# A change to a kernel

A Trainium2 kernel in raw Bass for eight cores. Each change is traced through the code before it is run; then its result is given, and at the end why.

## The inputs

The reference program's inputs, by name, type and shape, before any split over the cores:

~~~text
x: float32 [8, 256, 256]
ctx_1024: float32 [8, 77, 256]
g_xattn: float32 [2]
g_ffn: float32 [2]
L0_xattn_Wq: float32 [256, 256]
L0_xattn_Wk: float32 [256, 256]
L0_xattn_Wv: float32 [256, 256]
L0_xattn_Wo: float32 [256, 256]
L0_ffn_w1: float32 [1024, 256]
L0_ffn_b1: float32 [1024]
L0_ffn_w2: float32 [256, 1024]
L0_ffn_b2: float32 [256]
L1_xattn_W_q: float32 [256, 256]
L1_xattn_W_kv: float32 [256, 512]
L1_xattn_W_proj: float32 [256, 256]
L1_ffn_router_w: float32 [8, 256]
L1_ffn_router_b: float32 [8]
L1_ffn_expert_w: float32 [8, 256, 256]
L1_ffn_expert_b: float32 [8, 256]
~~~

## The kernel

This version passes the check below. Parts that the changes do not touch are left out, as marked.

~~~python
from contextlib import ExitStack
import concourse.bass as bass
from concourse import mybir
import numpy as np
F32 = mybir.dt.float32
F16 = mybir.dt.float16
BF16 = mybir.dt.bfloat16
ALU = mybir.AluOpType
ACT = mybir.ActivationFunctionType
AX = mybir.AxisListType
CORES = 8
P = 128
S, D = 256, 256
T, C = S // P, D // P
KEYS = 77
H, HD = 16, 16
F = 1024
FC = F // P
E = 8
HALF = 512
STRIPES = 4
STRIPE = P // STRIPES
# ... lines 23 to 25 left out
HK = H * KEYS
PC = -(-HK // P)
VH = 3
VW = HD + 1
FIRST_HEAD = [min(P * c // KEYS, H - VH) for c in range(PC)]
# ... lines 31 to 36 stand in the diff
XCLIP = EPS * EPS
HCLIP = EPS * EPS ** 0.5
IDENT, KMASK, VMASK, RANK = 0, P, P + 2 * 8, P + 2 * 8 + PC * VH
CTX = RANK + E
WK0 = CTX + C * KEYS
PACK_A = WK0 + C * D
class Attention:
    def __init__(self, sb, sem, layer, t, banks, x_in, before=None):
        n = f"a{layer}t{t}_"
        self.layer, self.t, self.banks, self.x_in = layer, t, banks, x_in
        self.score_bank = (2, 3, 0, 1) if t == 0 else (0, 1, 2, 3)
# ... lines 48 to 51 left out
        self.centred = sb(n + "centred", [P, D])
        self.xT = sb(n + "xT", [P, C, P])
# ... lines 54 to 60 stand in the diff
        self.x_out = sb(n + "x_out", [P, D])
        n = f"a{t}_"
        self.s_stats = before.s_stats if before else sem(n + "stats_steps")
        self.s_rstd = before.s_rstd if before else sem(n + "rstd_ready")
        self.s_xT_psum = before.s_xT_psum if before else sem(n + "xT_psum")
        self.s_xT = before.s_xT if before else sem(n + "xT_ready")
        self.s_q_psum = before.s_q_psum if before else sem(n + "q_psum")
        self.s_qT = before.s_qT if before else sem(n + "qT_ready")
        self.s_scores = before.s_scores if before else sem(n + "scores_psum")
        self.s_max = before.s_max if before else sem(n + "max_ready")
# ... lines 71 to 78 stand in the diff
        self.s_headsT = before.s_headsT if before else sem(n + "headsT_ready")
        self.s_out_psum = before.s_out_psum if before else sem(n + "out_psum")
        self.s_x_out = before.s_x_out if before else sem(n + "x_out_ready")
    def nth(self, n, steps=1):
        return self.layer * steps + n
    def bank(self, g):
        return self.banks[self.score_bank[g]]
class FeedForward:
    def __init__(self, sb, sem, t, banks):
        n = f"f{t}_"
        self.t, self.banks = t, banks
# ... lines 90 to 94 left out
        self.absmax = sb(n + "absmax", [P, 1])
# ... lines 96 to 101 stand in the diff
        self.sumsq = sb(n + "sumsq", [P, 2])
# ... lines 103 to 115 left out
        self.s_xm = sem(n + "xm_ready")
# ... lines 117 to 123 stand in the diff
        self.s_undo = sem(n + "undo_steps")
# ... lines 125 to 134 left out
        self.t, self.banks, self.spare = t, banks, spare
# ... lines 136 to 140 left out
        self.xT = sb(n + "xT", [P, C, P])
# ... lines 142 to 159 left out
        self.s_router = sem(n + "router_psum")
# ... lines 161 to 170 left out
def flamingo_kernel(nc, x, pack_a, wq0, wv0, wo0, w1, w2, layer1, experts, g_xattn, g_ffn, b1, b2,
                    router_w, router_b, expert_b, out):
    ctx = ExitStack()
    with ctx:
        def sb(n, shape, dt=F32):
            return ctx.enter_context(nc.sbuf_tensor(n, shape, dt))
        def sem(n):
            return ctx.enter_context(nc.semaphore(n))
        psum = [ctx.enter_context(nc.psum_tensor(f"bank{t}", [P, STRIPES, HALF], F32)) for t in range(T)]
        banks = [[psum[t][:, i, :] for i in range(STRIPES)] for t in range(T)]
        x_in = [sb(f"x_in{t}", [P, D]) for t in range(T)]
        first = sb("first", [P, PACK_A])
        ident = first[:, IDENT:IDENT + P]
        key_mask = [first[:, KMASK + 8 * n:KMASK + 8 * (n + 1)] for n in range(2)]
        value_mask = first[:, VMASK:VMASK + PC * VH]
# ... lines 186 to 194 left out
        wo = [wo0_sb, layer1_sb[:, 3, :, :]]
# ... lines 196 to 202 stand in the diff
        eb_sb = sb("eb_sb", [E, D])
        ones = sb("ones", [P, P])
        warm = sb("warm", [P, 64], BF16)
        pick = sb("pick", [KEYS, 3 * KEYS], F16)
        v_parts = sb("v_parts", [KEYS, 2, D], F16)
        minus_half = sb("minus_half", [P, 1])
        minus_magic = sb("minus_magic", [P, 1])
        seen = sb("seen", [P, 1])
# ... lines 211 to 217 stand in the diff
        w12_t = sb("w12_t", [P, 2, FC * D], BF16)
        w1t = w12_t[:, 0, :].rearrange("p (c f) -> p c f", c=C)
        w2t = w12_t[:, 1, :].rearrange("p (f d) -> p f d", f=FC)
        ew_high = sb("ew_high", [P, C, E, D], F16)
        ew_low = sb("ew_low", [P, C, E, D], F16)
        A0 = [Attention(sb, sem, 0, t, banks[t], x_in[t]) for t in range(T)]
        all_scores = [psum[t][:, :, 0:C * SK].rearrange("p g (o n) -> p g o n", o=C) for t in range(T)]
        FF = [FeedForward(sb, sem, t, banks[t]) for t in range(T)]
        A1 = [Attention(sb, sem, 1, t, banks[t], FF[t].x_out, A0[t]) for t in range(T)]
        EX = [Experts(sb, sem, t, banks[t], banks[0][2 + t]) for t in range(T)]
        s_x = [sem(f"x_loaded{t}") for t in range(T)]
        (s_first, s_wq0, s_wv0, s_wo0, s_w1, s_w2, s_layer1, s_ew0, s_ew1, s_gates_in, s_small) = (
# ... lines 230 to 236 stand in the diff
        s_k = [sem(f"k_blocks_ready{n}") for n in range(2)]
        s_v_psum = [sem(f"v_rows_psum{n}") for n in range(2)]
        s_v = [sem(f"v_blocks_ready{n}") for n in range(2)]
        s_v_ones = sem("v_ones_ready")
# ... lines 241 to 243 left out
        s_v_high = [sem(f"v_high{n}") for n in range(2)]
        s_v_low = [sem(f"v_low{n}") for n in range(2)]
        s_abs = [sem(f"abs_summed{n + 1}") for n in range(2)]
        s_abs_psum = [sem(f"abs_psum{n + 1}") for n in range(2)]
        s_mean = [sem(f"weight_mean_steps{n + 1}") for n in range(2)]
# ... lines 249 to 251 left out
        s_v1_copy = sem("values1_copied")
# ... lines 253 to 256 left out
        PIECES = abs_sum.shape[2]
# ... lines 258 to 262 left out
        def _(sp):
            sp.dma_start(x_in[0][:, :], x[0:P, :]).then_inc(s_x[0], 16)
            sp.dma_start(first[:, :], pack_a).then_inc(s_first, 16)
            sp.dma_start(x_in[1][:, :], x[P:S, :]).then_inc(s_x[1], 16)
            sp.dma_start(wq0_sb[:, :, :].rearrange("p c n -> p (c n)"), wq0).then_inc(s_wq0, 16)
            sp.dma_start(wv0_sb[:, :, :].rearrange("p c n -> p (c n)"), wv0).then_inc(s_wv0, 16)
            sp.dma_start(w12[:, 0, :], w1).then_inc(s_w1, 16)
            sp.dma_start(gates[:, 0:2], g_xattn.partition_broadcast(P)).then_inc(s_gates_in, 16)
            sp.dma_start(gates[:, 2:4], g_ffn.partition_broadcast(P)).then_inc(s_gates_in, 16)
# ... lines 272 to 278 stand in the diff
            sp.dma_start(eb_sb[:, :], expert_b).then_inc(s_small, 16)
            for c, done in enumerate((s_ew0, s_ew1)):
                sp.dma_start(ew[:, c, :, :].rearrange("p e n -> p (e n)"), experts[c]).then_inc(done, 16)
            for t in range(T):
                sp.wait_ge(EX[t].s_acc, E + 1)
                sp.dma_start(out[t * P:(t + 1) * P, :], EX[t].acc[0][:, :]).then_inc(EX[t].s_out, 16)
# ... lines 285 to 287 left out
        def _(pe):
            def keys(n, dst):
                pe.wait_ge((s_first, s_layer1)[n], 16)
                for o in range(C):
                    for k in range(C):
                        mm = pe.matmul(dst[o], wk[n][:, k, o * P:(o + 1) * P], ctx1[:, k, :],
                                       start=(k == 0), stop=(k == C - 1))
                    mm.then_inc(s_k_psum[n], 1)
            def values(n, dst):
                pe.wait_ge((s_wv0, s_layer1)[n], 16)
# ... lines 298 to 312 stand in the diff
                    mm = pe.transpose(dst[:, c * P:(c + 1) * P], src[:, c * P:(c + 1) * P], ident)
                mm.then_inc(done, 1)
            def query_turn(a):
                pe.wait_ge(a.s_stats, a.nth(3, 4))
                turn(a.centred, a.banks[0], a.s_xT_psum)
            def query(a):
                pe.wait_ge((s_wq0, s_layer1)[a.layer], 16)
                pe.wait_ge(a.s_xT, a.nth(1))
                for o in range(C):
                    for k in range(C):
                        mm = pe.matmul(a.banks[1][:, o * P:(o + 1) * P], wq[a.layer][:, k, o * P:(o + 1) * P],
                                       a.xT[:, k, :], start=(k == 0), stop=(k == C - 1))
                mm.then_inc(a.s_q_psum, 1)
            def scores(a):
# ... lines 327 to 335 stand in the diff
                        pe.matmul(all_scores[a.t][:, g, o, :], a.qT[rows, o, :],
                                  k_blocks[a.layer][rows, o, :, :].rearrange("p h k -> p (h k)"),
                                  start=True, stop=True, tile_position=(g * STRIPE, 0)).then_inc(a.s_scores, 1)
            def probs_turn(a):
                for b in range(3):
                    chunks = range(4 * b, min(4 * b + 4, PC))
                    last_row = min(P * (chunks[-1] + 1), HK) - 1
                    pe.wait_ge(s_fixed, 6)
                    pe.wait_ge(a.s_shifted, a.nth(C, C))
                    pe.wait_ge(a.s_probs, a.nth(last_row // OK + 1, C))
# ... lines 346 to 367 stand in the diff
            def attn_out(a):
                pe.wait_ge((s_wo0, s_layer1)[a.layer], 16)
                pe.wait_ge(a.s_headsT, a.nth(1))
                for c in range(C):
                    mm = pe.matmul(a.bank(1)[:, 0:D], a.headsT[:, c, :], wo[a.layer][:, c, :],
                                   start=(c == 0), stop=(c == C - 1))
                mm.then_inc(a.s_out_psum, 1)
# ... lines 375 to 392 stand in the diff
                    for n in range(4):
                        at = half * HALF + n * P
                        mm = pe.transpose(f.banks[half][:, n * P:(n + 1) * P], f.hm[:, at:at + P], ident)
                    mm.then_inc(f.s_hmT_psum, 1)
            def ff_out(f):
                pe.wait_ge(s_tern[1], PIECES)
                for c in range(FC):
# ... lines 400 to 403 left out
                    mm = pe.matmul(f.banks[2][:, 0:D], f.hqT[:, c, :], w2t[:, c, :], start=(c == 0), stop=(c == FC - 1))
                mm.then_inc(f.s_y_psum, 1)
            def expert_turn(e):
# ... lines 407 to 417 stand in the diff
            def bias(e):
                pe.wait_ge(e.s_mixT, 1)
                pe.wait_ge(s_small, SMALL)
                pe.matmul(e.banks[1][:, 0:D], e.mixT[:, :], eb_sb[:, :], start=True, stop=True).then_inc(e.s_bias_psum, 1)
            def expert_pair(e, g):
# ... lines 423 to 426 left out
                dst = e.pair_bank(g)
                for n, (xs, ws) in enumerate(((e.xT_high, ew_high), (e.xT_high, ew_low), (e.xT_low, ew_high))):
# ... lines 429 to 435 left out
                    for c in range(C):
                        mm = pe.matmul(dst[:, :], xs[:, c, :], ws[:, c, 2 * g:2 * g + 2, :].rearrange("p e o -> p (e o)"),
                                       start=(n == 0 and c == 0), stop=(n == 2 and c == C - 1))
                mm.then_inc(e.s_pair, 1)
            def keep_warm(n, bank):
                for _ in range(n):
                    pe.matmul(bank[0:64, :], warm[:, :], warm[:, :].unsqueeze(1).to_broadcast([P, HALF // 64, 64]),
                              start=True, stop=True)
            pe.wait_ge(s_fixed, 1)
            keep_warm(13, banks[1][1])
            pe.wait_ge(s_first, 16)
# ... lines 447 to 511 stand in the diff
            expert_pair(EX[0], 0)
# ... lines 513 to 519 left out
            expert_pair(EX[1], 0)
# ... lines 521 to 527 stand in the diff
        def _(act):
            def copy(dst, src, **more):
                return nc.scalar.activation(dst, src, ACT.Copy, **more)
            def turned(a):
                act.wait_ge(a.s_xT_psum, a.nth(1))
                copy(a.xT[:, :, :].rearrange("p c s -> p (c s)"), a.banks[0][:, 0:D]).then_inc(a.s_xT, 1)
# ... lines 534 to 541 left out
            def picks():
                act.wait_ge(s_first, 16)
                for n in range(3):
                    copy(pick[:, n * KEYS:(n + 1) * KEYS], ident[0:KEYS, 0:KEYS]).then_inc(s_pick, 1)
# ... lines 546 to 548 left out
            def soft(a, g):
                if g == 0:
                    act.wait_ge(a.s_rstd, a.nth(1))
# ... lines 552 to 562 stand in the diff
            def value_high(n, src):
                act.wait_ge(s_v_nat[n], 1)
                copy(v_parts[:, 0, :], src[0:KEYS, 0:D]).then_inc(s_v_high[n], 1)
# ... lines 566 to 570 left out
            def ternary(n, i):
                act.wait_ge(s_fixed, 4)
                act.wait_ge(s_round[n], i + 1)
                nc.scalar.activation(piece(w12_t, n, i), piece(w12_r, n, i), ACT.Sign,
                                     bias=minus_magic[:, 0:1]).then_inc(s_tern[n], 1)
# ... lines 576 to 592 stand in the diff
                nc.scalar.activation(w12[:, 0, f.t * F + half * HALF:f.t * F + (half + 1) * HALF], f.hid[:, at], ACT.Square,
                                     accum_out=f.sumsq[:, half:half + 1]).then_inc(f.s_gel, 1)
            def hidden_turned(f):
                act.wait_ge(f.s_hmT_psum, 1)
                copy(f.hqT[:, 0:4, :].rearrange("p c s -> p (c s)"), f.banks[0][:, :], bias=-MAGIC).then_inc(f.s_hqT_act, 1)
# ... lines 598 to 622 left out
            gate_tanh()
# ... lines 624 to 656 stand in the diff
            expert_high(1)
            gelu(FF[1], 0)
# ... lines 659 to 665 stand in the diff
            query(A1[0])
# ... lines 667 to 669 left out
            query(A1[1])
# ... lines 671 to 684 stand in the diff
            router(EX[0])
# ... lines 686 to 692 left out
        def _(dve):
# ... lines 694 to 700 left out
            def key_blocks(src):
                for o in range(C):
# ... lines 703 to 713 stand in the diff
            def norm(a):
                statistics(a.x_in[:, :], a, a.nth(0, 4))
                V.tensor_scalar(a.centred[:, :], a.x_in[:, :], a.mean_var[:, 0:1], None, ALU.subtract).then_inc(a.s_stats, 1)
                V.tensor_scalar(a.var_eps[:, :], a.mean_var[:, 1:2], EPS, None, ALU.add).then_inc(a.s_stats, 1)
# ... lines 718 to 723 left out
            def row_max(a, o):
                dve.wait_ge(a.s_scores, a.nth(C * STRIPES, C * STRIPES))
                V.tensor_reduce(a.row_max[:, 8 * o:8 * (o + 1)].rearrange("p (g h) -> p g h", h=SH), got(a, o),
                                AX.X, ALU.max).then_inc(a.s_max, 1)
            def shift(a, o):
                dve.wait_ge(a.s_max, a.nth(o + 1, C))
# ... lines 730 to 738 stand in the diff
                V.reciprocal(a.den_inv[:, :], got[:, :, HD]).then_inc(a.s_heads, 1)
                dve.wait_ge(a.s_heads, a.nth(1, 2))
                V.tensor_tensor(a.heads[:, :].rearrange("p (h d) -> p h d", h=H), got[:, :, 0:HD],
                                a.den_inv[:, :].unsqueeze(2).to_broadcast([P, H, HD]), ALU.mult).then_inc(a.s_heads, 1)
            def attn_out(a):
                dve.wait_ge(a.s_out_psum, a.nth(1))
# ... lines 745 to 747 left out
            def weight_mean(n, src):
                dve.wait_ge(s_abs_psum[n], 1)
                at = slice(n, n + 1)
                V.tensor_reduce(w_sum[:, at], src, AX.X, ALU.add).then_inc(s_mean[n], 1)
                dve.wait_ge(s_mean[n], 1)
                V.tensor_scalar(w_mean[:, at], w_sum[:, at], 1.0 / (F * D), EPS, ALU.mult, ALU.max).then_inc(s_mean[n], 1)
                dve.wait_ge(s_mean[n], 2)
                V.reciprocal(w_inv[:, at], w_mean[:, at]).then_inc(s_mean[n], 1)
                if n == 0:
                    V.tensor_copy(w_deq[:, at], w_mean[:, at]).then_inc(s_mean[n], 1)
                else:
                    dve.wait_ge(s_gate, 1)
                    V.tensor_scalar(w_deq[:, at], w_mean[:, at], gates[:, 2:3], None, ALU.mult).then_inc(s_mean[n], 1)
# ... lines 761 to 765 left out
            def ff_step(f):
# ... lines 767 to 771 left out
                V.reciprocal(f.step_inv[:, :], f.step[:, :]).then_inc(f.s_scale, 1)
            def ff_round(f):
                dve.wait_ge(f.s_scale, 3)
                V.tensor_scalar(f.xm[:, :], f.centred[:, :], f.step_inv[:, 0:1], MAGIC, ALU.mult, ALU.add).then_inc(f.s_xm, 1)
            def ff_undo(f):
                dve.wait_ge(s_mean[0], 4)
# ... lines 778 to 791 stand in the diff
                                apply_absolute_value=True).then_inc(f.s_hscale, 1)
            def hidden_step(f, half):
                dve.wait_ge(f.s_hscale, half * 2 + 1)
                if half == 0:
                    V.tensor_scalar(f.hstep[:, 0:1], f.hmax[:, 0:1], HCLIP, 1.0 / LEVELS, ALU.max, ALU.mult).then_inc(f.s_hscale, 1)
# ... lines 797 to 801 left out
            def hidden_round(f):
                dve.wait_ge(f.s_hscale, 5)
                for half in range(2):
                    at = slice(half * HALF, (half + 1) * HALF)
                    V.tensor_scalar(f.hm[:, at], f.hid[:, at], f.hstep_inv[:, 0:1], MAGIC, ALU.mult, ALU.add).then_inc(f.s_hm, 1)
            def hidden_norm(f):
                dve.wait_ge(f.s_gel, 4)
                V.tensor_scalar(f.hsum[:, :], f.sumsq[:, 0:1], f.sumsq[:, 1:2], F * EPS, ALU.add, ALU.add).then_inc(f.s_hsum, 1)
            def hidden_undo(f):
# ... lines 811 to 817 stand in the diff
                dve.wait_ge(f.s_hmT_psum, 2)
                V.tensor_scalar(f.hqT[:, 4:8, :].rearrange("p c s -> p (c s)"), f.banks[1][:, :], -MAGIC, None,
# ... lines 820 to 826 stand in the diff
            def expert_stats(e):
                dve.wait_ge(A1[e.t].s_x_out, A1[e.t].nth(1))
                statistics(A1[e.t].x_out[:, :], e)
                V.tensor_scalar(e.var_eps[:, :], e.mean_var[:, 1:2], EPS, None, ALU.add).then_inc(e.s_stats, 1)
# ... lines 831 to 858 left out
            def add_expert(e, n):
# ... lines 860 to 865 left out
                before = e.acc[(step - 1) % 2] if step else A1[e.t].x_out
# ... lines 867 to 879 left out
            dve.wait_ge(s_first, 16)
# ... lines 881 to 884 left out
            row_max(A0[0], 0)
# ... lines 886 to 907 stand in the diff
            ff_step(FF[0])
            attn_out(A0[1])
            ff_round(FF[0])
# ... lines 911 to 918 stand in the diff
            hidden_step(FF[0], 0)
# ... lines 920 to 929 stand in the diff
            hidden_max(FF[1], 1)
# ... lines 931 to 944 left out
            shift(A1[0], 0)
# ... lines 946 to 956 stand in the diff
            heads(A1[1])
# ... lines 958 to 985 left out
        def _(pool):
# ... lines 987 to 1010 left out
            def weight_round(n, i):
                pool.wait_ge(s_mean[n], 3)
                G.tensor_scalar(piece(w12_r, n, i), piece(w12, n, i), w_inv[:, n:n + 1], MAGIC, ALU.mult,
                                ALU.add).then_inc(s_round[n], 1)
            def key_blocks():
                pool.wait_ge(s_pair_mask, 2)
                pool.wait_ge(s_k1_copy, 1)
# ... lines 1018 to 1026 stand in the diff
                root(a.rstd, a.var_eps, a.s_stats, a.nth(4, 4), a.s_rstd)
            gate_b2()
# ... lines 1029 to 1042 left out
            root(FF[0].hnorm, FF[0].hsum, FF[0].s_hsum, 1, FF[0].s_norm)
            key_blocks()
# ... lines 1045 to 1051 stand in the diff
            expert_low(2)
            expert_scale(3)
# ... lines 1054 to 1071 left out
        for row in range(P):
            cst[row, KMASK + 8 * n + row // HD] = SCALES[n]
    for c in range(PC):
        for row in range(P):
# ... lines 1076 to 1097 left out
    for core in range(CORES):
# ... lines 1099 to 1108 left out
~~~

## The check

Each version is built for the chip and then run in the instruction-level simulator with its race detector on. The run must end, and the outputs must be finite and agree with the reference within bounds. A version can fail by a data race, a semaphore race, a deadlock, NaN or inf, wrong values, a read of memory that it has not written, or a refusal by the build. The simulator fills memory that was never written with NaN and refuses most reads of bytes that still belong to an earlier tile. The race detector takes semaphore waits and drains, with what follows from them, as order. Queue order serves between TensorE's matmuls and transposes, except in the row-tile case below; on another engine it does not order a compute instruction's write after an earlier compute instruction's read, whatever the distance. It also counts as data races, when nothing orders them, two engines on one PSUM bank and 32-partition quadrant, reads included; two matmuls from different row tiles of one tiling mode into one bank and quadrant; and two Pool instructions in which different Q7 cores both read or both write the same 16 partitions, the cores being counted from each operand's start partition. A wait on an engine's compute instruction covers its earlier compute instructions. Most reads of SBUF or PSUM bytes last written under another tensor's name are refused, padding included.

## Change 1, to the kernel above

~~~diff
--- before.py
+++ after.py
@@ -31,6 +31,7 @@
 EPS = 1e-5
 MAGIC = 12582912.0
 WSCALE = 1024.0
+PSCALE = 16384.0
 WARM_UP = 8
 SCALES = (HD ** -0.5, 1.0 / HD ** -0.5)
 LEVELS = 127.0
@@ -54,7 +55,7 @@
         self.qT = sb(n + "qT", [P, C, P])
         self.row_max = sb(n + "row_max", [P, H])
         self.probs = before.probs if before else sb(n + "probs", [P, PC * P])
-        self.probsT = before.probsT if before else sb(n + "probsT", [P, PC, P])
+        self.probsT = before.probsT if before else sb(n + "probsT", [P, 2, PC, P], F16)
         self.den_inv = sb(n + "den_inv", [P, H])
         self.heads = sb(n + "heads", [P, D])
         self.headsT = sb(n + "headsT", [P, C, P])
@@ -71,8 +72,8 @@
         self.s_shifted = before.s_shifted if before else sem(n + "shifted_ready")
         self.s_probs = before.s_probs if before else sem(n + "probs_ready")
         self.s_probsT_psum = before.s_probsT_psum if before else sem(n + "probsT_psum")
-        self.s_probsT_act = before.s_probsT_act if before else sem(n + "probsT_by_act")
-        self.s_probsT_dve = before.s_probsT_dve if before else sem(n + "probsT_by_dve")
+        self.s_probsT_high = before.s_probsT_high if before else sem(n + "probsT_high_ready")
+        self.s_probsT_low = before.s_probsT_low if before else sem(n + "probsT_low_ready")
         self.s_heads_psum = before.s_heads_psum if before else sem(n + "heads_psum")
         self.s_heads = before.s_heads if before else sem(n + "heads_steps")
         self.s_headsT_psum = before.s_headsT_psum if before else sem(n + "headsT_psum")
@@ -96,6 +97,7 @@
         self.step = sb(n + "step", [P, 1])
         self.step_inv = sb(n + "step_inv", [P, 1])
         self.undo = sb(n + "undo", [P, 2])
+        self.undo_invT = sb(n + "undo_invT", [STRIPE + 1, P])
         self.xm = sb(n + "xm", [P, D])
         self.xqT = sb(n + "xqT", [P, C, P], BF16)
         self.hid = sb(n + "hid", [P, F])
@@ -117,7 +119,6 @@
         self.s_xmT_psum = sem(n + "xmT_psum")
         self.s_xqT = sem(n + "xqT_ready")
         self.s_h_psum = sem(n + "h_psum")
-        self.s_hid = sem(n + "hid_ready")
         self.s_gel = sem(n + "gelus_and_squares")
         self.s_hsum = sem(n + "hsum_ready")
         self.s_hscale = sem(n + "hscale_steps")
@@ -196,7 +197,7 @@
         w12 = sb("w12", [P, 2, FC * D])
         ew = sb("ew", [P, C, E, D])
         gates = sb("gates", [P, 4])
-        b1_sb = sb("b1_sb", [P, F])
+        b1_rows = sb("b1_rows", [STRIPE + 1, HALF])
         b2_sb = sb("b2_sb", [P, D])
         rw_sb = sb("rw_sb", [P, C, E])
         rb_sb = sb("rb_sb", [1, E])
@@ -211,7 +212,7 @@
         table = sb("table", [P, 3])
         pair_mask = sb("pair_mask", [P, 2, SH])
         k_blocks = [sb(f"k_blocks{n}", [P, C, SH, KEYS]) for n in range(2)]
-        v_blocks = [sb(f"v_blocks{n}", [P, PC, VH, VW]) for n in range(2)]
+        v_blocks = [sb(f"v_blocks{n}", [P, 2, PC, VH, VW], F16) for n in range(2)]
         abs_sum = sb("abs_sum", [P, 2, 4])
         w_sum, w_mean, w_inv, w_deq = (sb(n, [P, 2]) for n in ("w_sum", "w_mean", "w_inv", "w_deq"))
         w12_r = sb("w12_r", [P, 2, FC * D])
@@ -230,7 +231,7 @@
             sem(n) for n in ("first_loaded", "wq0_loaded", "wv0_loaded", "wo0_loaded", "w1_loaded", "w2_loaded",
                              "layer1_loaded", "experts_loaded0", "experts_loaded1", "gates_loaded",
                              "small_loaded"))
-        SMALL = 5 * 16
+        SMALL = 6 * 16
         s_fixed = sem("fixed_ready")
         s_gate = sem("gates_ready")
         s_k_psum = [sem(f"k_psum{n}") for n in range(2)]
@@ -272,7 +273,9 @@
             sp.dma_start(wo0_sb[:, :, :].rearrange("p c n -> p (c n)"), wo0).then_inc(s_wo0, 16)
             sp.dma_start(w12[:, 1, :], w2).then_inc(s_w2, 16)
             sp.dma_start(layer1_sb[:, :, :, :].rearrange("p w c n -> p (w c n)"), layer1).then_inc(s_layer1, 16)
-            sp.dma_start(b1_sb[:, :], b1.partition_broadcast(P)).then_inc(s_small, 16)
+            for half in range(2):
+                sp.dma_start(b1_rows[half * STRIPE:half * STRIPE + 1, :],
+                             b1[half * HALF:(half + 1) * HALF].rearrange("(a f) -> a f", a=1)).then_inc(s_small, 16)
             sp.dma_start(b2_sb[:, :], b2.partition_broadcast(P)).then_inc(s_small, 16)
             sp.dma_start(rw_sb[:, :, :].rearrange("p c e -> p (c e)"), router_w).then_inc(s_small, 16)
             sp.dma_start(rb_sb[:, :], router_b.rearrange("(a e) -> a e", a=1)).then_inc(s_small, 16)
@@ -298,15 +301,14 @@
                 for k in range(C):
                     mm = pe.matmul(dst[0:KEYS, 0:D], ctx1[:, k, :], wv[n][:, k, :], start=(k == 0), stop=(k == C - 1))
                 mm.then_inc(s_v_nat[n], 1)
-            def value_rows(n, dst):
+            def value_rows(n, half, dst):
                 pe.wait_ge(s_pick, 3)
-                pe.wait_ge(s_v_low[n], 1)
+                pe.wait_ge((s_v_high, s_v_low)[half][n], 1)
                 for c in range(PC):
                     at = P * c % KEYS
                     h = FIRST_HEAD[c]
-                    for half in range(2):
-                        mm = pe.matmul(dst[:, c * VH * HD:(c + 1) * VH * HD], pick[:, at:at + P],
-                                       v_parts[:, half, h * HD:(h + VH) * HD], start=(half == 0), stop=(half == 1))
+                    mm = pe.matmul(dst[:, c * VH * HD:(c + 1) * VH * HD], pick[:, at:at + P],
+                                   v_parts[:, half, h * HD:(h + VH) * HD], start=True, stop=True)
                 mm.then_inc(s_v_psum[n], 1)
             def turn(src, dst, done):
                 for c in range(C):
@@ -327,9 +329,9 @@
                 pe.wait_ge(a.s_qT, a.nth(1))
                 pe.wait_ge(s_k[a.layer], C)
                 if a.layer == 0 and a.t == 1:
-                    pe.wait_ge(s_v[0], 1)
-                if a.layer == 1 and a.t == 0:
-                    pe.wait_ge(s_v1_copy, 1)
+                    pe.wait_ge(s_v[0], 2)
+                if a.layer == 1:
+                    pe.wait_ge(s_v1_copy, 2)
                 for o in range(C):
                     for g in range(STRIPES):
                         rows = slice(g * STRIPE, (g + 1) * STRIPE)
@@ -346,22 +348,22 @@
                     for n, c in enumerate(chunks):
                         mm = pe.transpose(a.bank(b)[:, n * P:(n + 1) * P], a.probs[:, c * P:(c + 1) * P], ident)
                     mm.then_inc(a.s_probsT_psum, 1)
-            def weigh(a, chunks=range(PC)):
-                pe.wait_ge(s_v[a.layer], 1)
-                pe.wait_ge(s_v_ones, 2)
-                for c in chunks:
-                    if c == 0:
-                        pe.wait_ge(a.s_probsT_act, a.nth(1, 2))
-                    if c == 4:
-                        pe.wait_ge(a.s_probsT_dve, a.nth(1))
-                    if c == 8:
-                        pe.wait_ge(a.s_probsT_act, a.nth(2, 2))
-                    h = FIRST_HEAD[c]
-                    mm = pe.matmul(a.bank(3)[:, h * VW:(h + VH) * VW], a.probsT[:, c, :],
-                                   v_blocks[a.layer][:, c, :, :].rearrange("p h w -> p (h w)"),
-                                   start=(c == 0), stop=(c == PC - 1), skip_group_check=True)
-                    if c == PC - 1:
-                        mm.then_inc(a.s_heads_psum, 1)
+            def weigh(a, b):
+                if b == 0:
+                    pe.wait_ge(s_v[a.layer], 2)
+                    pe.wait_ge(s_v_ones, 4)
+                chunks = range(4 * b, min(4 * b + 4, PC))
+                for part, parts_of_v in ((0, (0, 1)), (1, (0,))):
+                    pe.wait_ge((a.s_probsT_high, a.s_probsT_low)[part], a.nth(b + 1, 3))
+                    for c in chunks:
+                        h = FIRST_HEAD[c]
+                        for v in parts_of_v:
+                            mm = pe.matmul(a.bank(3)[:, h * VW:(h + VH) * VW], a.probsT[:, part, c, :],
+                                           v_blocks[a.layer][:, v, c, :, :].rearrange("p h w -> p (h w)"),
+                                           start=(c == 0 and part == 0 and v == 0), stop=(c == PC - 1 and part == 1),
+                                           skip_group_check=True)
+                if b == 2:
+                    mm.then_inc(a.s_heads_psum, 1)
             def heads_turn(a):
                 pe.wait_ge(a.s_heads, a.nth(2, 2))
                 turn(a.heads, a.bank(0), a.s_headsT_psum)
@@ -375,18 +377,32 @@
             def weight_sum(n, dst):
                 pe.wait_ge(s_fixed, 3)
                 pe.wait_ge(s_abs[n], PIECES)
+                if n == 0:
+                    pe.wait_ge(A0[0].s_probsT_low, 3)
+                else:
+                    pe.wait_ge(s_mean[0], 1)
                 pe.matmul(dst, ones[:, :], abs_sum[:, n, :], start=True, stop=True).then_inc(s_abs_psum[n], 1)
             def ff_turn(f):
                 pe.wait_ge(f.s_xm, 1)
+                if f.t == 0:
+                    pe.wait_ge(s_mean[1], 1)
                 turn(f.xm, f.banks[0], f.s_xmT_psum)
+            def undo_turn(f):
+                pe.wait_ge(f.s_undo, 2)
+                pe.transpose(f.banks[2][0:STRIPE + 1, 0:P], f.undo[:, 1:2].to_broadcast([P, STRIPE + 1]),
+                             ident).then_inc(f.s_xmT_psum, 1)
             def hidden(f):
-                pe.wait_ge(f.s_xqT, 1)
+                pe.wait_ge(f.s_xqT, 2)
                 pe.wait_ge(s_tern[0], PIECES)
                 for half in range(2):
                     for k in range(C):
-                        mm = pe.matmul(f.banks[1 + half][:, :], f.xqT[:, k, :], w1t[:, k, half * HALF:(half + 1) * HALF],
-                                       start=(k == 0), stop=(k == C - 1))
-                    mm.then_inc(f.s_h_psum, 1)
+                        pe.matmul(f.banks[1 + half][:, :], f.xqT[:, k, :], w1t[:, k, half * HALF:(half + 1) * HALF],
+                                  start=(k == 0), stop=False)
+                pe.wait_ge(s_small, SMALL)
+                for half in range(2):
+                    row = slice(half * STRIPE, half * STRIPE + 1)
+                    pe.matmul(f.banks[1 + half][:, :], f.undo_invT[row, :], b1_rows[row, :], start=False, stop=True,
+                              tile_position=(half * STRIPE, 0)).then_inc(f.s_h_psum, 1)
             def hidden_turn(f):
                 for half in range(2):
                     pe.wait_ge(f.s_hm, half + 1)
@@ -407,11 +423,12 @@
                 pe.wait_ge(e.s_stats, 4)
                 turn(e.xn, e.banks[0], e.s_xT_psum)
             def router(e):
+                pe.wait_ge(s_small, SMALL)
+                pe.matmul(e.banks[1][:, 0:E], ones[0:1, :], rb_sb[:, :], start=True, stop=False)
                 pe.wait_ge(e.s_xT, 1)
-                pe.wait_ge(s_small, SMALL)
                 for c in range(C):
-                    pe.matmul(e.banks[1][:, 0:E], e.xT[:, c, :], rw_sb[:, c, :], start=(c == 0), stop=False)
-                pe.matmul(e.banks[1][:, 0:E], ones[0:1, :], rb_sb[:, :], start=False, stop=True).then_inc(e.s_router, 1)
+                    mm = pe.matmul(e.banks[1][:, 0:E], e.xT[:, c, :], rw_sb[:, c, :], start=False, stop=(c == C - 1))
+                mm.then_inc(e.s_router, 1)
             def mix_turn(e):
                 pe.wait_ge(e.s_route, 8)
                 pe.transpose(e.banks[1][0:E, 0:P], e.mix[:, :], ident).then_inc(e.s_mixT_psum, 1)
@@ -447,65 +464,60 @@
             query_turn(A0[0])
             keys(0, [banks[1][2 + o][:, 0:KEYS] for o in range(C)])
             query(A0[0])
-            keep_warm(1, banks[1][1])
             query_turn(A0[1])
-            keep_warm(1, banks[1][1])
             scores(A0[0])
             values(0, banks[1][3])
             query(A0[1])
-            value_rows(0, banks[1][2])
+            value_rows(0, 0, banks[1][2])
+            value_rows(0, 1, banks[1][3])
             scores(A0[1])
             probs_turn(A0[0])
-            keep_warm(1, banks[0][1])
-            weight_sum(0, A0[0].bank(3)[:, H * VW:H * VW + PIECES])
-            pe.wait_ge(s_mean[0], 1)
-            weigh(A0[0])
+            weigh(A0[0], 0)
+            weigh(A0[0], 1)
+            weigh(A0[0], 2)
             probs_turn(A0[1])
-            weight_sum(1, banks[0][A0[0].score_bank[2]][:, D:D + PIECES])
             heads_turn(A0[0])
-            weigh(A0[1])
-            pe.wait_ge(s_mean[1], 1)
+            weigh(A0[1], 0)
+            weigh(A0[1], 1)
+            weigh(A0[1], 2)
+            weight_sum(0, banks[0][0][:, D:D + PIECES])
+            weight_sum(1, banks[0][0][:, D:D + PIECES])
             attn_out(A0[0])
             heads_turn(A0[1])
-            keep_warm(1, banks[0][1])
             attn_out(A0[1])
             pe.wait_ge(A0[0].s_x_out, 1)
             keys(1, [banks[0][3][:, o * KEYS:(o + 1) * KEYS] for o in range(C)])
             ff_turn(FF[0])
+            undo_turn(FF[0])
             hidden(FF[0])
             values(1, banks[1][3][:, 0:D])
             ff_turn(FF[1])
+            undo_turn(FF[1])
             hidden(FF[1])
-            keep_warm(3, banks[0][1])
             hidden_turn(FF[0])
-            keep_warm(1, banks[1][3])
             ff_out(FF[0])
-            keep_warm(3, banks[1][3])
             pe.wait_ge(s_k1_copy, 1)
-            value_rows(1, banks[0][3])
-            keep_warm(1, banks[1][3])
+            value_rows(1, 0, banks[0][3])
+            value_rows(1, 1, banks[1][3])
             hidden_turn(FF[1])
-            keep_warm(1, banks[1][3])
             query_turn(A1[0])
             ff_out(FF[1])
             query(A1[0])
-            keep_warm(3, banks[1][3])
             scores(A1[0])
             query_turn(A1[1])
             query(A1[1])
-            keep_warm(3, banks[1][3])
             scores(A1[1])
             probs_turn(A1[0])
-            weigh(A1[0], range(4))
-            weigh(A1[0], range(4, PC))
-            keep_warm(1, banks[0][0])
+            weigh(A1[0], 0)
+            weigh(A1[0], 1)
+            weigh(A1[0], 2)
             probs_turn(A1[1])
             heads_turn(A1[0])
             attn_out(A1[0])
-            weigh(A1[1])
-            keep_warm(2, banks[0][0])
+            weigh(A1[1], 0)
+            weigh(A1[1], 1)
+            weigh(A1[1], 2)
             expert_turn(EX[0])
-            keep_warm(1, banks[1][2])
             heads_turn(A1[1])
             router(EX[0])
             attn_out(A1[1])
@@ -521,7 +533,6 @@
             expert_pair(EX[1], 1)
             mix_turn(EX[1])
             expert_pair(EX[1], 2)
-            keep_warm(1, banks[0][0])
             bias(EX[1])
             expert_pair(EX[1], 3)
         @block.scalar
@@ -552,11 +563,11 @@
                 act.wait_ge(a.s_shifted, a.nth(g + 1, C))
                 nc.scalar.activation(a.probs[:, g * OK:(g + 1) * OK], a.probs[:, g * OK:(g + 1) * OK], ACT.Exp,
                                      scale=a.rstd[:, 0:1]).then_inc(a.s_probs, 1)
-            def probs_turned(a, b):
+            def probs_high(a, b):
                 act.wait_ge(a.s_probsT_psum, a.nth(b + 1, 3))
                 n = min(4, PC - 4 * b)
-                copy(a.probsT[:, 4 * b:4 * b + n, :].rearrange("p c s -> p (c s)"),
-                     a.bank(b)[:, 0:n * P]).then_inc(a.s_probsT_act, 1)
+                copy(a.probsT[:, 0, 4 * b:4 * b + n, :].rearrange("p c s -> p (c s)"),
+                     a.bank(b)[:, 0:n * P], scale=PSCALE).then_inc(a.s_probsT_high, 1)
             def heads_turned(a):
                 act.wait_ge(a.s_headsT_psum, a.nth(1))
                 copy(a.headsT[:, :, :].rearrange("p c s -> p (c s)"), a.bank(0)[:, 0:D]).then_inc(a.s_headsT, 1)
@@ -576,17 +587,22 @@
             def key_copy():
                 act.wait_ge(s_k_psum[1], C)
                 copy(keys1, banks[0][3][:, 0:C * KEYS]).then_inc(s_k1_copy, 1)
-            def value_copy():
-                act.wait_ge(s_v_psum[1], 1)
-                copy(v_blocks[1][:, :, :, 0:HD].rearrange("p c h d -> p (c h) d"),
-                     banks[0][3][:, 0:PC * VH * HD].rearrange("p (c d) -> p c d", d=HD)).then_inc(s_v1_copy, 1)
+            def value_copy(half):
+                act.wait_ge(s_v_psum[1], half + 1)
+                copy(v_blocks[1][:, half, :, :, 0:HD].rearrange("p c h d -> p (c h) d"),
+                     banks[half][3][:, 0:PC * VH * HD].rearrange("p (c d) -> p c d", d=HD)).then_inc(s_v1_copy, 1)
             def ff_turned(f):
                 act.wait_ge(f.s_xmT_psum, 1)
                 copy(f.xqT[:, :, :].rearrange("p c s -> p (c s)"), f.banks[0][:, 0:D], bias=-MAGIC).then_inc(f.s_xqT, 1)
+            def undo_turned(f):
+                act.wait_ge(f.s_xmT_psum, 2)
+                copy(f.undo_invT[:, :], f.banks[2][0:STRIPE + 1, 0:P]).then_inc(f.s_xqT, 1)
             def gelu(f, half):
-                act.wait_ge(f.s_hid, half + 1)
+                act.wait_ge(f.s_h_psum, half + 1)
+                act.wait_ge(f.s_undo, 1)
                 at = slice(half * HALF, (half + 1) * HALF)
-                nc.scalar.activation(f.hid[:, at], f.hid[:, at], ACT.Gelu).then_inc(f.s_gel, 1)
+                nc.scalar.activation(f.hid[:, at], f.banks[1 + half][:, :], ACT.Gelu,
+                                     scale=f.undo[:, 0:1]).then_inc(f.s_gel, 1)
             def square(f, half):
                 act.wait_ge(f.s_gel, half + 1)
                 at = slice(half * HALF, (half + 1) * HALF)
@@ -624,33 +640,37 @@
             soft(A0[0], 1)
             weight_abs(0, 2)
             weight_abs(0, 3)
-            probs_turned(A0[0], 0)
-            probs_turned(A0[0], 2)
+            probs_high(A0[0], 0)
+            probs_high(A0[0], 1)
+            probs_high(A0[0], 2)
             soft(A0[1], 0)
             weight_abs(1, 0)
             weight_abs(1, 1)
             soft(A0[1], 1)
             weight_abs(1, 2)
             weight_abs(1, 3)
-            probs_turned(A0[1], 0)
+            probs_high(A0[1], 0)
+            probs_high(A0[1], 1)
+            probs_high(A0[1], 2)
+            heads_turned(A0[0])
+            heads_turned(A0[1])
             ternary(0, 0)
-            probs_turned(A0[1], 2)
-            heads_turned(A0[0])
+            ternary(0, 1)
+            ternary(0, 2)
+            ternary(0, 3)
             ternary(1, 0)
             ternary(1, 1)
             ternary(1, 2)
-            ternary(0, 1)
-            heads_turned(A0[1])
-            ternary(0, 2)
             ternary(1, 3)
             expert_high(0)
-            ternary(0, 3)
             ff_turned(FF[0])
+            undo_turned(FF[0])
             gelu_table()
             gelu(FF[0], 0)
             value_high(1, banks[1][3][:, 0:D])
             gelu(FF[0], 1)
             ff_turned(FF[1])
+            undo_turned(FF[1])
             square(FF[0], 0)
             key_copy()
             square(FF[0], 1)
@@ -659,7 +679,8 @@
             gelu(FF[1], 1)
             hidden_turned(FF[0])
             square(FF[1], 0)
-            value_copy()
+            value_copy(0)
+            value_copy(1)
             hidden_turned(FF[1])
             square(FF[1], 1)
             turned(A1[0])
@@ -671,14 +692,16 @@
             exp_table()
             soft(A1[0], 0)
             soft(A1[0], 1)
-            probs_turned(A1[0], 0)
-            probs_turned(A1[0], 2)
+            probs_high(A1[0], 0)
+            probs_high(A1[0], 1)
+            probs_high(A1[0], 2)
             soft(A1[1], 0)
             soft(A1[1], 1)
             heads_turned(A1[0])
-            probs_turned(A1[1], 0)
+            probs_high(A1[1], 0)
+            probs_high(A1[1], 1)
             expert_high(4)
-            probs_turned(A1[1], 2)
+            probs_high(A1[1], 2)
             expert_high(5)
             expert_turned(EX[0])
             heads_turned(A1[1])
@@ -703,11 +726,16 @@
                     dve.wait_ge(s_k_psum[0], o + 1)
                     V.tensor_tensor(k_blocks[0][:, o, :, :], src[o].unsqueeze(1).to_broadcast([P, SH, KEYS]),
                                     pair_mask[:, 0, :].unsqueeze(2).to_broadcast([P, SH, KEYS]), ALU.mult).then_inc(s_k[0], 1)
-            def value_blocks(src):
-                dve.wait_ge(s_v_psum[0], 1)
-                V.tensor_tensor(v_blocks[0][:, :, :, 0:HD].rearrange("p c h d -> p (c h) d"),
+            def value_blocks(half, src):
+                dve.wait_ge(s_v_psum[0], half + 1)
+                V.tensor_tensor(v_blocks[0][:, half, :, :, 0:HD].rearrange("p c h d -> p (c h) d"),
                                 src[:, 0:PC * VH * HD].rearrange("p (c d) -> p c d", d=HD),
                                 value_mask.unsqueeze(2).to_broadcast([P, PC * VH, HD]), ALU.mult).then_inc(s_v[0], 1)
+            def value_ones():
+                dve.wait_ge(s_first, 16)
+                for n in range(2):
+                    V.memset(v_blocks[n][:, 1, :, :, HD].rearrange("p c h -> p (c h)"), 0.0).then_inc(s_v_ones, 1)
+                    V.tensor_copy(v_blocks[n][:, 0, :, :, HD].rearrange("p c h -> p (c h)"), value_mask).then_inc(s_v_ones, 1)
             def value_low(n, src):
                 dve.wait_ge(s_v_high[n], 1)
                 V.tensor_tensor(v_parts[:, 1, :], src[0:KEYS, 0:D], v_parts[:, 0, :], ALU.subtract).then_inc(s_v_low[n], 1)
@@ -730,9 +758,13 @@
                 V.tensor_tensor(a.probs[:, o * OK:(o + 1) * OK].rearrange("p (g h k) -> p g h k", g=STRIPES, h=SH), got(a, o),
                                 a.row_max[:, 8 * o:8 * (o + 1)].rearrange("p (g h) -> p g h", h=SH).unsqueeze(3)
                                 .to_broadcast([P, STRIPES, SH, KEYS]), ALU.subtract).then_inc(a.s_shifted, 1)
-            def probs_turned(a):
-                dve.wait_ge(a.s_probsT_psum, a.nth(2, 3))
-                V.tensor_copy(a.probsT[:, 4:8, :].rearrange("p c s -> p (c s)"), a.bank(1)[:, :]).then_inc(a.s_probsT_dve, 1)
+            def probs_low(a, b):
+                dve.wait_ge(a.s_probsT_high, a.nth(b + 1, 3))
+                n = min(4, PC - 4 * b)
+                V.scalar_tensor_tensor(a.probsT[:, 1, 4 * b:4 * b + n, :].rearrange("p c s -> p (c s)"),
+                                       a.bank(b)[:, 0:n * P], PSCALE,
+                                       a.probsT[:, 0, 4 * b:4 * b + n, :].rearrange("p c s -> p (c s)"),
+                                       ALU.mult, ALU.subtract).then_inc(a.s_probsT_low, 1)
             def heads(a):
                 dve.wait_ge(a.s_heads_psum, a.nth(1))
                 got = a.bank(3)[:, 0:H * VW].rearrange("p (h w) -> p h w", h=H)
@@ -778,14 +810,8 @@
                 dve.wait_ge(f.s_norm, 1)
                 dve.wait_ge(f.s_scale, 2)
                 V.tensor_scalar(f.undo[:, 0:1], f.step[:, :], f.norm[:, 0:1], w_deq[:, 0:1], ALU.mult, ALU.mult).then_inc(f.s_undo, 1)
-            def hidden(f, half):
-                dve.wait_ge(f.s_h_psum, half + 1)
-                if half == 0:
-                    dve.wait_ge(f.s_undo, 1)
-                    dve.wait_ge(s_small, SMALL)
-                at = slice(half * HALF, (half + 1) * HALF)
-                V.scalar_tensor_tensor(f.hid[:, at], f.banks[1 + half][:, :], f.undo[:, 0:1], b1_sb[:, at],
-                                       ALU.mult, ALU.add).then_inc(f.s_hid, 1)
+                dve.wait_ge(f.s_undo, 1)
+                V.reciprocal(f.undo[:, 1:2], f.undo[:, 0:1]).then_inc(f.s_undo, 1)
             def hidden_max(f, half):
                 dve.wait_ge(f.s_gel, half + 1)
                 V.tensor_reduce(f.hmax[:, half:half + 1], f.hid[:, half * HALF:(half + 1) * HALF], AX.X, ALU.max,
@@ -811,7 +837,7 @@
                 dve.wait_ge(s_mean[1], 4)
                 dve.wait_ge(f.s_hscale, 4)
                 V.tensor_scalar(f.hundo[:, 0:1], f.hstep[:, 1:2], w_deq[:, 1:2], F ** 0.5, ALU.mult, ALU.mult).then_inc(f.s_undo, 1)
-                dve.wait_ge(f.s_undo, 2)
+                dve.wait_ge(f.s_undo, 3)
                 dve.wait_ge(f.s_norm, 2)
                 V.tensor_scalar(f.hundo[:, 1:2], f.hundo[:, 0:1], f.hnorm[:, 0:1], None, ALU.mult).then_inc(f.s_undo, 1)
             def hidden_turned(f):
@@ -820,7 +846,7 @@
                                 ALU.add).then_inc(f.s_hqT_dve, 1)
             def ff_out(f):
                 dve.wait_ge(f.s_y_psum, 1)
-                dve.wait_ge(f.s_undo, 3)
+                dve.wait_ge(f.s_undo, 4)
                 dve.wait_ge(f.s_x_bias, 1)
                 V.scalar_tensor_tensor(f.x_out[:, :], f.banks[2][:, 0:D], f.hundo[:, 1:2], f.x_bias[:, :],
                                        ALU.mult, ALU.add).then_inc(f.s_x_out, 1)
@@ -886,22 +912,25 @@
             shift(A0[0], 0)
             value_low(0, banks[1][3])
             row_max(A0[0], 1)
-            dve.wait_ge(s_first, 16)
-            for n in range(2):
-                V.tensor_copy(v_blocks[n][:, :, :, HD].rearrange("p c h -> p (c h)"), value_mask).then_inc(s_v_ones, 1)
-            value_blocks(banks[1][2])
+            value_ones()
+            value_blocks(0, banks[1][2])
+            value_blocks(1, banks[1][3])
             shift(A0[0], 1)
             for a in A0:
                 V.memset(a.probs[:, HK:], 0.0).then_inc(s_fixed, 1)
             row_max(A0[1], 0)
             row_max(A0[1], 1)
             shift(A0[1], 0)
-            weight_mean(0, A0[0].bank(3)[:, H * VW:H * VW + PIECES])
-            probs_turned(A0[0])
+            probs_low(A0[0], 0)
+            probs_low(A0[0], 1)
+            probs_low(A0[0], 2)
             shift(A0[1], 1)
             heads(A0[0])
-            probs_turned(A0[1])
-            weight_mean(1, banks[0][A0[0].score_bank[2]][:, D:D + PIECES])
+            probs_low(A0[1], 0)
+            probs_low(A0[1], 1)
+            probs_low(A0[1], 2)
+            weight_mean(0, banks[0][0][:, D:D + PIECES])
+            weight_mean(1, banks[0][0][:, D:D + PIECES])
             heads(A0[1])
             attn_out(A0[0])
             ff_norm(FF[0], A0[0].x_out)
@@ -911,8 +940,6 @@
             ff_norm(FF[1], A0[1].x_out)
             ff_undo(FF[0])
             ff_step(FF[1])
-            hidden(FF[0], 0)
-            hidden(FF[0], 1)
             ff_round(FF[1])
             hidden_max(FF[0], 0)
             ff_undo(FF[1])
@@ -920,10 +947,8 @@
             hidden_max(FF[0], 1)
             value_low(1, banks[1][3][:, 0:D])
             hidden_step(FF[0], 1)
-            hidden(FF[1], 0)
             hidden_norm(FF[0])
             hidden_round(FF[0])
-            hidden(FF[1], 1)
             hidden_max(FF[1], 0)
             hidden_turned(FF[0])
             hidden_step(FF[1], 0)
@@ -946,11 +971,15 @@
             shift(A1[0], 1)
             row_max(A1[1], 0)
             row_max(A1[1], 1)
-            probs_turned(A1[0])
+            probs_low(A1[0], 0)
+            probs_low(A1[0], 1)
+            probs_low(A1[0], 2)
             shift(A1[1], 0)
             shift(A1[1], 1)
             heads(A1[0])
-            probs_turned(A1[1])
+            probs_low(A1[1], 0)
+            probs_low(A1[1], 1)
+            probs_low(A1[1], 2)
             attn_out(A1[0])
             expert_stats(EX[0])
             expert_norm(EX[0])
@@ -1018,9 +1047,9 @@
                 for o in range(C):
                     G.tensor_tensor(k_blocks[1][:, o, :, :], keys1[:, o * KEYS:(o + 1) * KEYS].unsqueeze(1).to_broadcast([P, SH, KEYS]),
                                     pair_mask[:, 1, :].unsqueeze(2).to_broadcast([P, SH, KEYS]), ALU.mult).then_inc(s_k[1], 1)
-            def value_blocks():
-                pool.wait_ge(s_v1_copy, 1)
-                own = v_blocks[1][:, :, :, 0:HD].rearrange("p c h d -> p (c h) d")
+            def value_blocks(half):
+                pool.wait_ge(s_v1_copy, half + 1)
+                own = v_blocks[1][:, half, :, :, 0:HD].rearrange("p c h d -> p (c h) d")
                 G.tensor_tensor(own, own, value_mask.unsqueeze(2).to_broadcast([P, PC * VH, HD]), ALU.mult).then_inc(s_v[1], 1)
             pool.wait_ge(s_fixed, 2)
             for a in A0:
@@ -1045,7 +1074,8 @@
             root(FF[1].hnorm, FF[1].hsum, FF[1].s_hsum, 1, FF[1].s_norm)
             root(A1[0].rstd, A1[0].var_eps, A1[0].s_stats, A1[0].nth(4, 4), A1[0].s_rstd)
             root(A1[1].rstd, A1[1].var_eps, A1[1].s_stats, A1[1].nth(4, 4), A1[1].s_rstd)
-            value_blocks()
+            value_blocks(0)
+            value_blocks(1)
             expert_scale(1)
             expert_low(1)
             expert_scale(2)
~~~

### Trace

1. The diff, hunk by hunk.
- PSCALE is added. `probsT` becomes fp16 [P, 2, PC, P]. The act/dve semaphores become `s_probsT_high` and `s_probsT_low`.
- `undo_invT` [33, P] is new. `s_hid` goes. `b1_sb` becomes `b1_rows` [33, 512]. `v_blocks` becomes fp16 with a high/low axis. SMALL is 96.
- SP: two b1 row loads. PE: `value_rows` per half, `scores` waits, `weigh` per b, `weight_sum`, `ff_turn`, `undo_turn`, `hidden`, `router`; order changed and keep_warm calls removed.
- ACT: `probs_high`, `value_copy(half)`, `undo_turned`, gelu from PSUM, order.
- DVE: `value_blocks(half)`, `value_ones`, `probs_low`, reciprocal in `ff_undo`, hidden removed, order. Pool: `value_blocks(half)`.

2. Space and counts. `probsT` was 10·128·4 = 5120 bytes and is now 2·10·128·2 = 5120; `v_blocks` stays 2040. b1 loses 2048 and two `undo_invT` add 1024. Small loads are b1 twice, b2, rw, rb and eb, six in all, so 96 is right.

3. Layer 0 values. `value_rows(0, 0, banks[1][2])` waits `s_v_high`; that bank held keys, and `scores(A0[0])` earlier waited `s_k[0]` = 2, so the key reads are over. Half 1 goes into banks[1][3], which held the natural values read by ACT and DVE; it waits `s_v_low`, and value_low itself waits `s_v_high`, so both readers are done. Ten chunks of 48 columns make 480. Each has start=True, which clears bits and not data, and columns are disjoint. `scores(A0[1])` overwrites both banks after `s_v[0]` 2. This closes.

4. Layer 1 values. banks[0][3] held keys(1); `pe.wait_ge(s_k1_copy, 1)` precedes. banks[1][3] is released by `s_v_low[1]`. Copies go to `s_v1_copy` 1 and 2, Pool masks each half, `s_v[1]` reaches 2, and both A1 scores wait for `s_v1_copy` 2. `v_parts` is rewritten only after `s_v_nat[1]`, a PE increment behind the layer 0 picks. The ones column: two instructions per n, four in all, matching the wait on 4, and each column HD of both halves is written before weigh.

5. probs_high and probs_low. For b = 0, 1, 2 the chunks are 0–3, 4–7, 8–9. ACT reads bank(b), increments high; DVE waits the same count, then reads that bank: no ACT/DVE collision. The DVE operands are one PSUM and one SBUF tensor, which the Trainium skill's PSUM page permits (at most one PSUM tensor input). Layer 1 counts are 4 to 6 and `a.nth(b + 1, 3)` gives 4, 5, 6. Reuse of `probsT` in A1: DVE's old read ends in low 3, weigh waits for it, later transposes follow on PE, and ACT waits for those. Values: exp is at most 1, times 16384 fits fp16; the scale cancels in the denominator since column HD shares it.

6. weigh. The only start is c = 0, part 0, v = 0; it clears the bank's bits, c = 1 (h = 1, columns 17–67) adds on set columns and overwrites clear ones, and the last chunk ends at column 272. Part 1 of b = 0 only adds. The bank's old scores were read before `s_shifted`, which probs_turn awaited. Closed.

7. weight_sum moves to banks[0][0] columns 256–259. For A0[0], bank(2) is banks[0][0]; the wait `A0[0].s_probsT_low, 3` ends both readers. The second sum waits `s_mean[0]` 1, the DVE reduce. `ff_turn(FF[0])` waits `s_mean[1]` 1. No overlap remains.

8. Could the order deadlock? PE: weigh(A0[1]), both sums, attn_out(A0[0]), heads_turn(A0[1]). DVE: lows of A0[1], weight_mean 0 and 1, heads(A0[1]). ACT: highs, heads_turned(A0[0]), heads_turned(A0[1]), then ternary. Each need is earlier in its queue. In layer 1, ACT's heads_turned(A1[0]) stands before the A1[1] highs; PE runs heads_turn(A1[0]) and attn_out(A1[0]) before weigh(A1[1]), and DVE runs heads(A1[0]) before those lows. Part of Pool's middle is left out; its printed waits are all on earlier work. For FF[1], ff_undo follows hidden_max(FF[0], 0), which needs only gelu(FF[0], 0). No cycle in the printed lines.

9. undo. s_undo runs 1 (undo), 2 (reciprocal), 3, 4 (hundo); undo_turn waits 2, hidden_undo 3, ff_out 4. The transpose writes 33 partitions of banks[t][2]. For t = 0 that bank's heads were read by ACT before attn_out(A0[0]); for t = 1 its probs were read before weigh ended. `hidden` waits `s_xqT` 2, after ACT's read. All 33 rows of `undo_invT` are written; only b1 rows 0 and 32 are read, both loaded. Algebra: undo·(h + b1/undo) = undo·h + b1.

10. Is the bias matmul ordered after the full ones? Bank 1+half gets K=128 matmuls, then K=1 at rows 0 or 32. The kept bits are set on all 512 columns, so it adds. The full and the 32-row matmul are not two row tiles of one tiling mode. The before code also issued `keep_warm(3, banks[1][3])`, then `scores(A1[1])`, whose g = 3 tile at row 96 writes that bank, with only queue order. Half 0 and half 1 use different banks. No data conflict.

11. Can `s_h_psum` 1 come from half 1? The two increments sit on row tiles 0 and 32 and gelu half 0 waits for 1, a partial wait that `s_scores` never had. The Trainium skill's TensorE page says matmuls start and end in program order, even between packed tiles, and by the check a wait on an engine's compute instruction covers its earlier compute instructions. So half 0 increments first. A detector that drops queue order across row tiles for increments too would flag this; the stated exception leaves some doubt.

12. gelu replaces the DVE readers. `hid` first gets written by gelu, after `s_undo` 1. `square` overwrites w12 half 0; all four ternary(0, i) precede on ACT, each behind Pool's round, so the reads are over. hidden_turn rewrites banks 0 and 1 after `s_hm`, downstream of both gelus.

13. router writes before its `s_xT` wait. For t = 0, banks[0][1] was A1[0]'s weigh bank, read before heads_turn(A1[0]). For t = 1, banks[1][1] held attn_out(A1[1]); router's later `s_xT` needs expert_turn(EX[1]), which must precede it on PE, and that waits `e.s_stats` 4, after the x_out read. Closed, though its call is in left-out lines.

14. Weighing. Every bank reuse found has a wait. The riskiest new access is gelu half 0 reading bank 1 on `f.s_h_psum` 1; program-order completion on TensorE closes it. The forecast is a pass, with a semaphore race across the two row tiles as the main alternative.

Verdict before the run: it passes the check (chance of passing: 66 in 100).

### Result

The version passed the check.

## Why change 1 passed

A near version failed with a data race:

~~~text
PsumBankConflict: PSUM bank conflict (core 0): Activation READ(bank1) and the earlier PE WRITE(bank1) both use PSUM bank 7, partitions 0-31, and nothing orders them: the earlier instruction is PE instruction #229 and engine Activation is only synchronized with PE instructions through #228.
Prior Instruction I-396 :  PE Matmult out=[dt.float32@bank1_set+1536:[[2048, 64], [1, 512]]] in=[dt.bfloat16@warm_set:[[64, 128], [0, 8], [1, 64]], dt.bfloat16@warm_set:[[64, 128], [1, 64]]] start_tensor_calc=True stop_tensor_calc=True tile_size=(128, 64) tile_position=(0, 0) 
[cut]
~~~

From that version to this one:

~~~diff
--- before.py
+++ after.py
@@ -465,7 +465,5 @@
             keys(0, [banks[1][2 + o][:, 0:KEYS] for o in range(C)])
             query(A0[0])
-            keep_warm(1, banks[1][1])
             query_turn(A0[1])
-            keep_warm(1, banks[1][1])
             scores(A0[0])
             values(0, banks[1][3])
@@ -475,5 +473,4 @@
             scores(A0[1])
             probs_turn(A0[0])
-            keep_warm(1, banks[0][1])
             weigh(A0[0], 0)
             weigh(A0[0], 1)
@@ -488,5 +485,4 @@
             attn_out(A0[0])
             heads_turn(A0[1])
-            keep_warm(1, banks[0][1])
             attn_out(A0[1])
             pe.wait_ge(A0[0].s_x_out, 1)
@@ -499,23 +495,16 @@
             undo_turn(FF[1])
             hidden(FF[1])
-            keep_warm(3, banks[0][1])
             hidden_turn(FF[0])
-            keep_warm(1, banks[1][3])
             ff_out(FF[0])
-            keep_warm(3, banks[1][3])
             pe.wait_ge(s_k1_copy, 1)
             value_rows(1, 0, banks[0][3])
             value_rows(1, 1, banks[1][3])
-            keep_warm(1, banks[1][3])
             hidden_turn(FF[1])
-            keep_warm(1, banks[1][3])
             query_turn(A1[0])
             ff_out(FF[1])
             query(A1[0])
-            keep_warm(3, banks[1][3])
             scores(A1[0])
             query_turn(A1[1])
             query(A1[1])
-            keep_warm(3, banks[1][3])
             scores(A1[1])
             probs_turn(A1[0])
@@ -523,5 +512,4 @@
             weigh(A1[0], 1)
             weigh(A1[0], 2)
-            keep_warm(1, banks[0][0])
             probs_turn(A1[1])
             heads_turn(A1[0])
@@ -530,7 +518,5 @@
             weigh(A1[1], 1)
             weigh(A1[1], 2)
-            keep_warm(2, banks[0][0])
             expert_turn(EX[0])
-            keep_warm(1, banks[1][2])
             heads_turn(A1[1])
             router(EX[0])
@@ -548,5 +534,4 @@
             mix_turn(EX[1])
             expert_pair(EX[1], 2)
-            keep_warm(1, banks[0][0])
             bias(EX[1])
             expert_pair(EX[1], 3)
~~~

The change most easily breaks at the new use of bank 7, `banks[1][3]`. `value_rows(1, 1, banks[1][3])` fills it, and ACT's `value_copy(1)` reads it after `act.wait_ge(s_v_psum[1], half + 1)`, a count of 2. No later PE write to that bank may come before the copy. In this version the next one is `scores(A1[1])`, behind `if a.layer == 1:` and `pe.wait_ge(s_v1_copy, 2)`. `hidden_turn(FF[1])`, `ff_out(FF[1])` and `query(A1[0])` use other banks.

The near version had `keep_warm(1, banks[1][3])` directly after `value_rows(1, 1, banks[1][3])`, with no wait between them. The message fits: I-396 is a warm-up matmul into `bank1_set+1536`, it is PE instruction #229, and Activation is synchronized only through #228, the last pick: counting PE's matmuls and transposes from the top, `value_rows(1, 1, banks[1][3])` ends at #228 and this filler is #229. The ACT reader is not named; the printed ACT wait that this pick satisfies is the one in `value_copy(1)`. The rule is the check's, and the PSUM page's too: two engines on one bank and quadrant need an order. That filler would also have overwritten the values.

In the kernel before the change the same filler was harmless, because the values went to `banks[0][3]`.

On a chip. No chip run of this version is shown, and a pass in the simulator leaves that open.

The trace in hindsight. The forecast was right. Step 4 decided it: it places half 1 in `banks[1][3]` and has both A1 scores wait for `s_v1_copy` 2. It did not say that no filler stands between the rows and that wait, though step 1 noted that `keep_warm` calls were removed. Step 14 named gelu on `f.s_h_psum` as riskiest, while the near run broke at bank 7. The result settles step 11's doubt: increments from row tiles 0 and 32 brought no semaphore race report. It also settles step 10's matmuls of differing tile size in one bank, for the simulator only. Step 8 (Pool's middle) and step 13 (the second router call) rested partly on left-out lines.

To carry over. When a change moves data into a PSUM bank that warm-up matmuls also use, list every PE write to that bank between the producer and its reader's completion wait, fillers included, since a filler has no wait of its own.
